# A change to a kernel

A Trainium2 kernel in raw Bass. Each change is traced through the code before it is run; then its result is given, and at the end why.

## The inputs

From the reference program:

~~~python
kernel_name = 'mk_gnn_preln_d4_gnn_r64_9f0d3f'
~~~

The reference program's inputs, by name, type and shape:

~~~text
x: float32 [50000, 128]
src: int32 [25000]
dst: int32 [25000]
edge_attr_16: float32 [25000, 16]
L0_gnn_Ws: float32 [5, 128, 128]
L0_gnn_Wes: float32 [5, 16, 128]
L0_gnn_a_srcs: float32 [5, 128]
L0_gnn_a_dsts: float32 [5, 128]
L0_gnn_a_edges: float32 [5, 128]
L0_gnn_biases: float32 [5, 128]
L0_gnn_mid_ws: float32 [3, 128, 128]
L1_gnn_W: float32 [128, 128]
L1_gnn_b_lin: float32 [128]
L1_gnn_alpha: float32 [1, 4, 64]
L1_gnn_bias: float32 [128]
L2_gnn_nbr_w: float32 [128, 128]
L2_gnn_self_w: float32 [128, 128]
L2_gnn_b: float32 [128]
L3_gnn_Ws0: float32 [128, 256]
L3_gnn_Wn0: float32 [128, 256]
L3_gnn_b0: float32 [256]
L3_gnn_Ws1: float32 [256, 256]
L3_gnn_Wn1: float32 [256, 256]
L3_gnn_b1: float32 [256]
L3_gnn_Ws2: float32 [256, 128]
L3_gnn_Wn2: float32 [256, 128]
L3_gnn_b2: float32 [128]
~~~

## The kernel

This version passes the check below. Parts that the changes do not touch are left out, as marked.

~~~python
import math
from contextlib import ExitStack
import concourse.bass as bass
from concourse import mybir
F32 = mybir.dt.float32
I32 = mybir.dt.int32
U8 = mybir.dt.uint8
ACT = mybir.ActivationFunctionType
ALU = mybir.AluOpType
AX = mybir.AxisListType.X
P = 128
D = 128
MAC = 512
K4 = MAC // P
# ... lines 15 to 18 left out
class Signals:
    SOFT = ("slot", "put", "x_in", "ns_zero", "soft")
    kept = []
    def __init__(self, nc, tag):
        self.nc, self.tag, self.stack, self.named, self.taken = nc, tag, ExitStack(), {}, 0
# ... lines 24 to 31 left out
    def end(self):
        if self.taken:
            first = min(s.num for s in self.kept)
            self.nc.gpsimd.dma_reset(range(first, first + len(self.kept)))
        for s in self.named.values():
            self.nc.gpsimd.sem_clear(s)
        self.nc.all_engine_barrier()
        self.stack.close()
def node_rows(t, g, n):
    if isinstance(g, int):
        r = min(g * MAC, n - MAC)
        return t[r:r + MAC, :].rearrange("(p k) f -> p k f", k=K4)
    v = t[0:n // MAC * MAC, :].rearrange("(g p k) f -> g p k f", p=P, k=K4)
    return v[bass.ds(g, 1)].rearrange("a p k f -> p (a k) f")
def edge_rows(t, m):
    v = t.rearrange("(m k p) f -> m p k f", p=P, k=K4)
    return v[m] if isinstance(m, int) else v[bass.ds(m, 1)].rearrange("a p k f -> p (a k) f")
def chunk(t, m, w):
    return t[:, m * w:(m + 1) * w] if isinstance(m, int) else t[:, bass.ds(m * w, w)]
class Dims:
    def __init__(self, n, e):
        self.N, self.E = n, e
        self.NM = -(-n // MAC)
        self.NM += self.NM % 2
        self.NP = self.NM * MAC
        self.EM = -(-e // MAC)
        self.ET, self.EP, self.QP = 4 * self.EM, MAC * self.EM, 2 * self.EM
        self.U = 7 if self.EM % 7 == 0 else 1
        assert n >= (self.NM - 1) * MAC and self.QP <= P
# ... lines 61 to 66 left out
def prepare_edges(nc, c, src, dst, ea):
    d, S = c.d, Signals(nc, "edges")
    QP, ET, E, NP = d.QP, d.ET, d.E, d.NP
# ... lines 70 to 72 left out
        def sb(name, shape, dt=F32):
            return st.enter_context(nc.sbuf_tensor(f"{S.tag}_{name}", shape, dt))
# ... lines 75 to 83 left out
        block = st.enter_context(nc.Block())
# ... lines 85 to 128 left out
            v.tensor_copy(dR[:], di[:]).then_inc(S("rows"), 1)
# ... lines 130 to 141 left out
            v.tensor_scalar(c.last[:, 255:256], dR[:, 255:256], nf[:], None, ALU.not_equal).then_inc(S("last"), 1)
# ... lines 143 to 188 left out
def prepare_tiles(nc, c):
    d, S = c.d, Signals(nc, "tiles")
    with ExitStack() as st:
        def sb(name, shape, dt=F32):
            return st.enter_context(nc.sbuf_tensor(f"{S.tag}_{name}", shape, dt))
# ... lines 194 to 200 left out
        block = st.enter_context(nc.Block())
# ... lines 202 to 205 left out
        def _(sp):
            def load(m, pars):
                for b in pars:
                    g = m + b
                    sp.wait_ge(S("bfree"), g + 1)
                    sp.sem_inc(S("sp_pass"), 1)
                    sp.dma_start(db[b][:], bcast(c.dstRow, g)).then_inc(S(f"d_in{b}"), 16)
                    sp.dma_start(sbc[b][:], bcast(c.srcRow, g)).then_inc(S(f"s_in{b}"), 16)
            pairs(sp, d.EM, load)
        @block.scalar
        def _(act):
            def store(m, pars):
                for b in pars:
                    g = m + b
                    act.wait_ge(S("sf_done"), g + 1)
                    act.dma_start(chunk(c.SF, g, 2 * MAC), sf[b][:]).then_inc(S(f"sf_out{b}"), 16)
                    act.wait_ge(S(f"sf_out{b}"), (g - b) * 8 + 16)
                    act.sem_inc(S("sf_free"), 1)
            pairs(act, d.EM, store)
        @block.vector
        def _(v):
# ... lines 227 to 229 left out
            def tiles(m, pars):
                for b in pars:
# ... lines 232 to 236 left out
                    for k in range(K4):
                        col = slice(k * P, (k + 1) * P)
                        v.tensor_scalar(sf[b][:, col], db[b][:, col], c.dstF[:, bass.ds(g * 4 + k, 1)], None, ALU.is_equal)
                        before = db[b][:, k * P - 1:k * P] if k else tail[1 - b][:]
# ... lines 241 to 266 left out
        def _(pool):
            pool.iota(spareI[:], pattern=[[1, 1]], base=d.NP, channel_multiplier=1).then_inc(S("spare"), 1)
    S.end()
def prepare_weights(nc, c, w):
    d, S = c.d, Signals(nc, "weights")
    QP, EL_ROWS = d.QP, 256
    qf, rem = d.E // 256, d.E % 256
    with ExitStack() as st:
        def sb(name, shape, dt=F32):
            return st.enter_context(nc.sbuf_tensor(f"{S.tag}_{name}", shape, dt))
# ... lines 277 to 288 left out
        mid = sb("mid", [P, 3, D])
        ps = st.enter_context(nc.psum_tensor("w_ps", [P, 512], F32))
        psv = st.enter_context(nc.psum_tensor("v_ps", [P, 5, 16], F32))
        block = st.enter_context(nc.Block())
# ... lines 293 to 318 left out
        def _(sp):
            for dst, src in loads:
                sp.dma_start(dst, src).then_inc(S("w_in"), 16)
            sp.wait_ge(S("ea_clear"), 1)
            ea = w["edge_attr_16"]
            sp.dma_start(eat[0:qf, :, :], ea[0:qf * 256, :].rearrange("(q j) f -> q j f", j=256)).then_inc(S("ea_in"), 16)
            if rem:
                sp.dma_start(eat[qf:qf + 1, 0:rem, :], ea[qf * 256:d.E, :].rearrange("(q j) f -> q j f", q=1)).then_inc(S("ea_in2"), 16)
        @block.gpsimd
        def _(pool):
# ... lines 329 to 332 left out
            for g in range(0, total, 64):
                n = min(64, total - g)
                pool.dma_start(c.NS.rearrange("(p a) f -> p a f", p=P)[:, g:g + n, :],
                               c.zero[:].rearrange("p (a f) -> p a f", a=1).broadcast_to([P, n, D])).then_inc(S("ns_zero"), 16)
            pool.wait_ge(S("ns_zero"), 16 * len(range(0, total, 64)))
        @block.vector
        def _(v):
            v.wait_ge(S("w_in"), 16 * len(loads))
            for l in range(5):
# ... lines 342 to 346 left out
                v.tensor_reduce(c.W0[:, l, D:D + 2], prod[:, 0:2, :], AX, ALU.add).then_inc(S("w0_ext"), 1)
            v.memset(c.W5[:, D:D + 8], 0.0)
            v.memset(c.blin[:, D:D + 8], 0.0).then_inc(S("ext_clear"), 1)
# ... lines 350 to 356 left out
            for i in range(3):
                beta = math.log(THETA / (i + 1) + 1.0)
                v.tensor_scalar(mid[:, i, :], mid[:, i, :], beta, None, ALU.mult).then_inc(S("beta_m"), 1)
                v.wait_ge(S("beta_m"), i + 1)
                v.scalar_tensor_tensor(out=c.M[:, i, :], in0=c.ident[:], scalar=1.0 - beta, in1=mid[:, i, :],
                                       op0=ALU.mult, op1=ALU.add).then_inc(S("mid"), 1)
# ... lines 363 to 367 left out
            v.tensor_copy(vbc[:], vcol[:].unsqueeze(2).broadcast_to([16, 5, P])).then_inc(S("vbc"), 1)
# ... lines 369 to 374 left out
            for l in range(5):
                if l:
                    v.wait_ge(S("el"), l)
                v.tensor_tensor(pe_prod[:], eat[:], vrow[:, l, :].unsqueeze(1).broadcast_to([P, 256, 16]), ALU.mult).then_inc(S("ea_prod"), 1)
# ... lines 379 to 381 left out
            v.tensor_scalar(c.bm[:], ps[:, 0:3], 1.0 - ALPHA, None, ALU.mult).then_inc(S("bm"), 1)
        @block.tensor
        def _(pe):
            pe.wait_ge(S("mid"), 3)
# ... lines 386 to 394 left out
class Norm:
    def __init__(self, st, nc, S, name, par):
        def sb(n, shape):
            return [st.enter_context(nc.sbuf_tensor(f"{S.tag}_{name}_{n}{i}", shape, F32)) for i in range(par)]
        self.S, self.name = S, name
        self.st, self.mv, self.ve = sb("st", [P, K4, 6]), sb("mv", [P, K4, 2]), sb("ve", [P, K4])
        self.sd, self.rs, self.nm = sb("sd", [P, K4]), sb("rs", [P, K4]), sb("nm", [P, K4])
    def stats(self, v, b, g, x):
        S, n = self.S, self.name
# ... lines 404 to 407 left out
        S, n = self.S, self.name
# ... lines 409 to 414 left out
        S, n = self.S, self.name
# ... lines 416 to 418 left out
        S, n = self.S, self.name
# ... lines 420 to 422 left out
        S, n = self.S, self.name
        v.wait_ge(S(n + "_sd"), g + 1)
        v.reciprocal(self.rs[b][:], self.sd[b][:]).then_inc(S(n + "_rs"), 1)
    def shift(self, v, b, g):
        S, n = self.S, self.name
        v.wait_ge(S(n + "_rs"), g + 1)
        v.scalar_tensor_tensor(out=self.nm[b][:], in0=self.mv[b][:, :, 0], scalar=-1.0, in1=self.rs[b][:],
                               op0=ALU.mult, op1=ALU.mult).then_inc(S(n + "_nm"), 1)
    def vector(self, v, gb, x):
        for g, b in gb:
            self.stats(v, b, g, x[b])
        for step in (self.moments, self.variance, self.recip, self.shift):
            for g, b in gb:
                step(v, b, g)
    def apply(self, act, b, g, out, x, done):
        S, n = self.S, self.name
        act.wait_ge(S(n + "_nm"), g + 1)
        for k in range(K4):
            last = act.activation(out[:, k, :], x[:, k, :], ACT.Relu, bias=self.nm[b][:, k:k + 1], scale=self.rs[b][:, k:k + 1])
        last.then_inc(done, 1)
def turn(pe, out, src, ident, done):
    for k in range(K4):
        last = pe.transpose(out[:, k * P:(k + 1) * P], src[:, k, :], ident)
    last.then_inc(done, 1)
def turn_back(pe, out, src, ident, done):
    for k in range(K4):
        last = pe.transpose(out[:, k, :], src[:, k * P:(k + 1) * P], ident)
    last.then_inc(done, 1)
def rows_of(pe, out, hT, w, done):
# ... lines 452 to 527 stand in the diff
                for l in (1, 2, 3):
                    for g, b in gb:
                        v.wait_ge(S(f"hp{l}"), g + 1)
                        v.wait_ge(S("x0s"), g + 1)
                        v.scalar_tensor_tensor(out=t[b][:], in0=hp[l][b][:, :, 0:D], scalar=1.0 - ALPHA, in1=x0s[b][:],
                                               op0=ALU.mult, op1=ALU.add).then_inc(S(f"t{l}"), 1)
                    for g, b in gb:
                        v.wait_ge(S(f"z{l}"), g + 1)
                        v.scalar_tensor_tensor(out=tT[b][:], in0=z[b][:], scalar=0.01, in1=z[b][:],
# ... lines 537 to 632 stand in the diff
        self.c, self.S = c, S
        self.low = st.enter_context(nc.sbuf_tensor(f"{S.tag}_low", [4, c.d.QP + 1], F32))
        self.zero = st.enter_context(nc.sbuf_tensor(f"{S.tag}_zero", [4, c.d.QP + 1], F32))
        self.back = st.enter_context(nc.sbuf_tensor(f"{S.tag}_back", [4, c.d.QP + 1], F32))
        self.psE = st.enter_context(nc.psum_tensor(f"{S.tag}_psE", [P, 512], F32))
        self.psC = st.enter_context(nc.psum_tensor(f"{S.tag}_psC", [P, 512], F32))
    def start(self, v):
        S = self.S
        v.memset(self.low[:], -BIG)
        v.memset(self.zero[:], 0.0)
        v.memset(self.back[:], 0.0).then_inc(S("edges_set"), 1)
        v.wait_ge(S("edges_set"), 1)
    def parts(self, kind):
        c, q = self.c, self.c.d.QP
        if kind == "sum":
            return c.contF, c.wholeF, c.runF, self.zero, 0.0, ALU.mult, ALU.add
        if kind == "max":
            return c.negF, c.negWholeF, c.negRunF, self.low, -BIG, ALU.add, ALU.max
        return c.contB, c.wholeB, c.runB, self.back, 0.0, ALU.mult, ALU.add
    def vector(self, v, name, kind, heads, out, vals):
        S, q = self.S, self.c.d.QP
# ... lines 654 to 672 left out
    def tensor(self, pe, name, kind, heads, out):
        S, q, c = self.S, self.c.d.QP, self.c
# ... lines 675 to 677 left out
        pe.transpose(self.psE[0:heads, 0:q], out[0:q, 0:heads, edge], c.ident[0:q, 0:q]).then_inc(S(name + "_end"), 1)
        pe.wait_ge(S(name + "_c"), 1)
        carried = ends[0:heads, 1:q + 1] if kind == "spread" else ends[0:heads, 0:q]
        pe.transpose(self.psC[0:q, 0:heads], carried, c.ident[0:heads, 0:heads]).then_inc(S(name + "_carry"), 1)
def edge_degrees(nc, c):
    d, S = c.d, Signals(nc, "degrees")
    q = d.QP
    with ExitStack() as st:
        def sb(name, h=1):
            return st.enter_context(nc.sbuf_tensor(f"{S.tag}_{name}", [P, h, 256], F32))
# ... lines 688 to 691 left out
        block = st.enter_context(nc.Block())
# ... lines 693 to 711 left out
        def _(pe):
# ... lines 713 to 717 left out
            for j in range(2):
                last = pe.transpose(ps[:, j, 0:q], inv[0:q, 0, j * P:(j + 1) * P], c.ident[0:q, 0:q])
            last.then_inc(S("inv_cols"), 1)
    S.end()
class Gather:
    def __init__(self, st, nc, c, S, width, dt=F32):
        self.c, self.S, self.U = c, S, c.d.U
        self.ring = [st.enter_context(nc.sbuf_tensor(f"{S.tag}_ring{j}", [P, K4, width], dt)) for j in range(self.U)]
        self.ix = [st.enter_context(nc.sbuf_tensor(f"{S.tag}_ix{j}", [P, K4], I32)) for j in range(self.U)]
    def rows(self, pool, table, idx):
        S, U = self.S, self.U
        pool.sem_inc(S("ring_free"), U)
        with pool.Fori(0, self.c.d.EM // U) as i:
            for j in range(U):
                m = i * U + j
                pool.wait_ge(S("ring_free"), m + 1)
                pool.sem_inc(S("pool_pass"), 1)
                pool.tensor_copy(self.ix[j][:], chunk(idx, m, K4)).then_inc(S("ix"), 1)
                pool.wait_ge(S("ix"), m + 1)
                pool.sem_inc(S("pool_pass"), 1)
                for k in range(K4):
                    pool.indirect_dma_start(out=self.ring[j][:, k, :], out_offset=None, in_=table,
                                            in_offset=bass.IndirectOffsetOnAxis(ap=self.ix[j][:, k:k + 1], axis=0)
                                            ).then_inc(S(f"slot{j}"), 16)
    def each(self, eng, use):
        with eng.Fori(0, self.c.d.EM // self.U) as i:
# ... lines 744 to 796 stand in the diff
        g = Gather(st, nc, c, S, table.shape[1])
        block = st.enter_context(nc.Block())
        @block.gpsimd
        def _(pool):
            g.rows(pool, table, c.idxD)
        @block.sync
        def _(sp):
            def store(m, j):
                sp.sem_inc(S("sp_pass"), 1)
                sp.dma_start(edge_rows(target, m), g.ring[j][:]).then_inc(S(f"out{j}"), 16)
            g.each(sp, store)
        @block.vector
        def _(v):
            def use(m, j):
                if scores:
                    v.tensor_copy(chunk(c.SL, m, K4), g.ring[j][:, :, D])
                    v.tensor_copy(chunk(c.SD, m, K4), g.ring[j][:, :, D + 1]).then_inc(S("cols"), 1)
                    v.wait_ge(S("cols"), m + 1)
            with v.Fori(0, d.EM // d.U) as i:
                for j in range(d.U):
                    v.wait_ge(S(f"slot{j}"), i * 64 + 64)
                    use(i * d.U + j, j)
                    v.wait_ge(S(f"out{j}"), i * 16 + 16)
                    v.sem_inc(S("ring_free"), 1)
# ... lines 821 to 830 stand in the diff
    with ExitStack() as st:
        g = Gather(st, nc, c, S, c.TW[l])
        block = st.enter_context(nc.Block())
        @block.gpsimd
        def _(pool):
            g.rows(pool, c.HP[l], c.idxS)
        @block.scalar
        def _(act):
            g.each(act, lambda m, j: act.activation(chunk(c.G, m, MAC).rearrange("p (k f) -> p k f", k=K4),
                                                    g.ring[j][:, :, 0:D], ACT.Copy).then_inc(S("g_copied"), 1))
        @block.vector
        def _(v):
            def use(m, j):
                v.tensor_copy(chunk(c.SS, m, K4 * H).rearrange("p (k h) -> p k h", h=H),
                              g.ring[j][:, :, D:D + H]).then_inc(S("s_copied"), 1)
                v.wait_ge(S("s_copied"), m + 1)
                v.wait_ge(S("g_copied"), m + 1)
                v.sem_inc(S("ring_free"), 1)
            g.each(v, use)
    S.end()
def attention(nc, c, l):
    d, S = c.d, Signals(nc, f"att{l}")
    H = 4 if l == 5 else 1
    q = d.QP
    with ExitStack() as st:
        def sb(name):
            return st.enter_context(nc.sbuf_tensor(f"{S.tag}_{name}", [P, H, 256], F32))
        s, sf, u, y, z = sb("s"), sb("sf"), sb("u"), sb("y"), sb("z")
        runs = Runs(st, nc, c, S)
        psS, psD, psL = (st.enter_context(nc.psum_tensor(f"{S.tag}_ps{n}", [P, H * 2, P], F32)) for n in "SDL")
        if H == 1:
            pad = st.enter_context(nc.psum_tensor(f"{S.tag}_pad", [P, 2, P], F32))
        block = st.enter_context(nc.Block())
# ... lines 864 to 888 left out
        def _(act):
            act.wait_ge(S("s_less"), 1)
            act.activation(s[0:q], s[0:q], ACT.Exp).then_inc(S("exp"), 1)
            act.wait_ge(S("sf_less"), 1)
            act.activation(sf[0:q], sf[0:q], ACT.Exp).then_inc(S("exp"), 1)
# ... lines 894 to 932 left out
def gat_messages(nc, c, l):
    d, S = c.d, Signals(nc, f"msg{l}")
    H = 4 if l == 5 else 1
    TW = c.TW[l]
    with ExitStack() as st:
        def two(name, shape, dt=F32):
            return [st.enter_context(nc.sbuf_tensor(f"{S.tag}_{name}{i}", shape, dt)) for i in range(2)]
        def bank(name, shape):
            return [st.enter_context(nc.psum_tensor(f"{S.tag}_{name}{i}", shape, F32)) for i in range(2)]
# ... lines 942 to 946 left out
        rows = two("rows", [P, K4, D + 8])
        ix = two("ix", [P, K4], I32)
        scrap = two("scrap", [P, 1])
        psA, psM, psR = bank("psA", [P, MAC]), bank("psM", [P, MAC]), bank("psR", [P, K4, 256])
        ln = Norm(st, nc, S, "ln", 2) if l == 4 else None
        block = st.enter_context(nc.Block())
# ... lines 953 to 956 left out
        def k4(t):
            return t[:].rearrange("p (k f) -> p k f", k=K4)
        @block.sync
        def _(sp):
            def load(m, pars):
# ... lines 962 to 964 left out
                    sp.sem_inc(S("sp_pass"), 1)
# ... lines 966 to 975 left out
        def _(pool):
            def body(m, pars):
# ... lines 978 to 984 left out
                if l == 5:
                    for b in pars:
# ... lines 987 to 989 left out
                        pool.sem_inc(S("pool_pass"), 1)
                        pool.tensor_copy(ix[b][:], chunk(c.canonI, g, K4)).then_inc(S("ix"), 1)
                        pool.wait_ge(S("ix"), g + 1)
                        pool.sem_inc(S("pool_pass"), 1)
                        for k in range(K4):
                            pool.indirect_dma_start(out=c.X2, out_offset=bass.IndirectOffsetOnAxis(ap=ix[b][:, k:k + 1], axis=0),
                                                    in_=mix[b][:, k * P:(k + 1) * P], in_offset=None, bounds_check=d.N - 1,
                                                    oob_is_err=False).then_inc(S(f"put{b}"), 16)
# ... lines 998 to 1005 left out
        def _(v):
# ... lines 1007 to 1009 left out
            def body(m, pars):
# ... lines 1011 to 1018 left out
                for b in pars:
                    g = m + b
                    v.wait_ge(S("msg"), g + 3)
                    for k in range(K4):
                        v.wait_ge(S(f"agg{(k - 1) % 4}"), g + 1)
                        before = agg[b][:, k * P - 1:k * P] if k else agg[1 - b][:, MAC - 1:MAC]
# ... lines 1025 to 1027 left out
                for b in pars:
# ... lines 1029 to 1031 left out
                        v.tensor_scalar(hT[b][:], agg[b][:], c.b0col[:], None, ALU.add).then_inc(S("x0"), 1)
                        v.wait_ge(S("x0"), g + 3)
                        v.wait_ge(S(f"x0_out{b}"), (g - b) * 8 + 16)
                        v.tensor_scalar(mix[b][:], hT[b][:], ALPHA, None, ALU.mult).then_inc(S("x0s"), 1)
# ... lines 1036 to 1039 left out
                    else:
                        v.wait_ge(S("turned"), g + 1)
                        bias = c.b4row if l == 4 else c.b5row
# ... lines 1043 to 1126 left out
        def _(pe):
            pe.sem_inc(S("msg"), 2)
            def body(m, pars):
# ... lines 1130 to 1141 left out
                if l == 0:
                    ready, base = "x0", 3
                elif l < 4:
# ... lines 1145 to 1148 left out
                    ready, base = "hT", 1
                else:
# ... lines 1151 to 1159 left out
                    ready, base = "hT", 1
# ... lines 1161 to 1167 left out
def sum_by_source(nc, c):
    d, S = c.d, Signals(nc, "bysrc")
    with ExitStack() as st:
        def two(name, shape, dt=F32):
            return [st.enter_context(nc.sbuf_tensor(f"{S.tag}_{name}{i}", shape, dt)) for i in range(2)]
        x, r, rows = two("x", [P, K4, D]), two("r", [P, K4, D]), two("rows", [P, K4, D])
# ... lines 1174 to 1178 left out
        block = st.enter_context(nc.Block())
        @block.gpsimd
        def _(pool):
            def gathers(g, b):
                pool.wait_ge(S("r"), g + 1)
                pool.sem_inc(S("pool_pass"), 1)
                pool.tensor_copy(gix[b][:], chunk(c.idxD, g, K4)).then_inc(S("gix"), 1)
                pool.wait_ge(S("gix"), g + 1)
                pool.sem_inc(S("pool_pass"), 1)
                for k in range(K4):
                    pool.indirect_dma_start(out=x[b][:, k, :], out_offset=None, in_=c.X2,
                                            in_offset=bass.IndirectOffsetOnAxis(ap=gix[b][:, k:k + 1], axis=0)
                                            ).then_inc(S(f"slot{b}"), 16)
            def adds(g, b):
                pool.wait_ge(S("summed"), g + 1)
                pool.wait_ge(S("put"), g * 64 + 16)
                pool.sem_inc(S("pool_pass"), 1)
                pool.tensor_copy(pix[b][:], chunk(c.accI, g, K4)).then_inc(S("pix"), 1)
                pool.wait_ge(S("pix"), g + 1)
                for k in range(K4):
                    pool.wait_ge(S("put"), g * 64 + k * 16 + 16)
                    pool.sem_inc(S("pool_pass"), 1)
                    pool.indirect_dma_start(out=c.NS, out_offset=bass.IndirectOffsetOnAxis(ap=pix[b][:, k:k + 1], axis=0),
                                            in_=rows[b][:, k, :], in_offset=None, bounds_check=d.NP + P - 1,
                                            oob_is_err=True, compute_op=ALU.add).then_inc(S("put"), 16)
# ... lines 1204 to 1212 left out
        def _(sp):
            def body(m, pars):
                for b in pars:
                    g = m + b
                    sp.wait_ge(S("same"), g + 1)
                    sp.sem_inc(S("sp_pass"), 1)
                    sp.dma_start(sbc[b][:], chunk(c.srcRow.rearrange("(a e) -> a e", a=1), g, MAC).broadcast_to([P, MAC])).then_inc(S(f"s_in{b}"), 16)
            pairs(sp, d.EM, body)
# ... lines 1221 to 1254 left out
            pe.sem_inc(S("rows_free"), 2)
# ... lines 1256 to 1269 left out
                    pe.sem_inc(S("rows_free"), 1)
# ... lines 1271 to 1273 left out
def nodes_sage(nc, c, out):
    d, S = c.d, Signals(nc, "sagen")
    N, NM = d.N, d.NM
    with ExitStack() as st:
        def two(name, shape, dt=F32):
            return [st.enter_context(nc.sbuf_tensor(f"{S.tag}_{name}{i}", shape, dt)) for i in range(2)]
        xin, xk, ns, r, th = two("xin", [P, K4, D]), two("xk", [P, K4, D]), two("ns", [P, K4, D]), two("r", [P, K4, D]), two("th", [P, K4, D])
        nsT, rT, nb = two("nsT", [P, MAC]), two("rT", [P, MAC]), two("nb", [P, K4, D])
# ... lines 1282 to 1284 left out
        ln0, ln1 = Norm(st, nc, S, "ln0", 2), Norm(st, nc, S, "ln1", 2)
        def bank(name):
            return [st.enter_context(nc.psum_tensor(f"{S.tag}_{name}{i}", [P, MAC], F32)) for i in range(2)]
        psT, psW, psO = bank("psT"), bank("psW"), [bank("psOa"), bank("psOb")]
        block = st.enter_context(nc.Block())
        def k4(t):
            return t[:].rearrange("p (k f) -> p k f", k=K4)
        def macros(eng, body):
            if NM // 2 - 1:
                with eng.Fori(0, NM // 2 - 1) as i:
                    body(i * 2, ((i * 2, 0), (i * 2 + 1, 1)))
            body(NM - 2, ((NM - 2, 0), (NM - 1, 1)))
        @block.gpsimd
        def _(pool):
            pool.sem_inc(S("xin_free"), 2)
# ... lines 1300 to 1303 left out
                    pool.sem_inc(S("pool_pass"), 1)
# ... lines 1305 to 1309 left out
                    pool.sem_inc(S("pool_pass"), 1)
                    pool.tensor_copy(xk[b][:], xin[b][:]).then_inc(S("xk"), 1)
                    pool.wait_ge(S("xk"), g + 1)
                    pool.sem_inc(S("xin_free"), 1)
# ... lines 1314 to 1325 left out
                        sp.sem_inc(S("sp_pass"), 1)
# ... lines 1327 to 1329 left out
                    sp.sem_inc(S("rows_free"), 1)
# ... lines 1331 to 1369 left out
            act.sem_inc(S("rows_free"), 2)
            def copies(gb, out_, src, ready, done):
                for g, b in gb:
                    act.wait_ge(S(ready), g + 1)
                    act.activation(out_[b][:], src[b][:], ACT.Copy).then_inc(S(done), 1)
# ... lines 1375 to 1447 left out
    d, S = c.d, Signals(nc, f"sage{s}")
    FI, FO = (1, 2, 2)[s], (2, 2, 1)[s]
    table = (c.R3, c.H[0], c.H[1])[s]
    with ExitStack() as st:
        def two(name, shape, dt=F32):
            return [st.enter_context(nc.sbuf_tensor(f"{S.tag}_{name}{i}", shape, dt)) for i in range(2)]
        def bank(name):
            return [st.enter_context(nc.psum_tensor(f"{S.tag}_{name}{i}", [P, MAC], F32)) for i in range(2)]
        ring, gw = two("ring", [P, K4, FI * D]), two("gw", [P, K4, FI * D])
# ... lines 1457 to 1460 left out
        hd, xd = two("hd", [P, K4, D]), two("xd", [P, K4, D])
        new = [two(f"new{o}_", [P, MAC]) for o in range(FO)]
        rows = two("rows", [P, K4, FO * D])
        scrap = two("scrap", [P, 1])
        psA, psO = [bank("psA0"), bank("psA1")], [bank("psO0"), bank("psO1")]
        block = st.enter_context(nc.Block())
        n_in = 16 * (2 if s == 0 else 3 if s == 1 else 4)
        stores = [f"new_out{o}_" for o in range(FO)] + ["rows_out"] if s < 2 else []
        def k4(t):
            return t[:].rearrange("p (k f) -> p k f", k=K4)
# ... lines 1471 to 1476 left out
                    pool.sem_inc(S("pool_pass"), 1)
                    pool.tensor_copy(gix[b][:], chunk(c.idxS, g, K4)).then_inc(S("gix"), 1)
                    pool.wait_ge(S("gix"), g + 1)
                    pool.sem_inc(S("pool_pass"), 1)
# ... lines 1481 to 1489 left out
                    pool.sem_inc(S("pool_pass"), 1)
                    pool.tensor_copy(six[b][:], chunk(c.canonI, g, K4)).then_inc(S("six"), 1)
                    pool.wait_ge(S("six"), g + 1)
                    pool.sem_inc(S("pool_pass"), 1)
# ... lines 1494 to 1519 left out
                    sp.sem_inc(S("sp_pass"), 1)
# ... lines 1521 to 1659 left out
    rows = d.N + d.EP
    c.TW = [D + 2] * 5 + [D + 8]
    with ExitStack() as st:
        def sb(name, shape, dt=F32):
            return st.enter_context(nc.sbuf_tensor(name, shape, dt))
        def dram(name, shape, dt=F32):
            return nc.dram_tensor(name, shape, dt).ap()
        c.HP = [dram(f"hp_table{l}", (rows, c.TW[l])) for l in range(6)]
        c.X2 = out if stop < 4 else dram("x2_table", (d.N, D))
# ... lines 1669 to 1671 left out
        c.POS = dram("slot_table", (d.NP, 1), I32)
        c.dstRow, c.srcRow = dram("dst_row", (d.EP,)), dram("src_row", (d.EP,))
        c.SF = dram("same_dst_tiles", (P, d.EM * 2 * MAC), U8)
        c.XD = dram("x_of_dst", (d.EP, D))
        c.X0T = dram("x0_of_dst_T", (P, d.EP))
        c.HT = [dram("h1_of_dst_T", (2 * P, d.EP)), dram("h2_of_dst_T", (2 * P, d.EP))]
        c.ident, c.upper, c.zero = sb("ident", [P, P]), sb("upper", [P, P]), sb("zero", [P, D])
        c.contF, c.contB, c.negF = sb("contF", [P, 4, 256]), sb("contB", [P, 4, 256]), sb("negF", [P, 4, 256])
        c.runF, c.runB, c.negRunF = sb("runF", [P, 256]), sb("runB", [P, 256]), sb("negRunF", [P, 256])
        c.last, c.negLast = sb("last", [P, 256]), sb("negLast", [P, 256])
# ... lines 1682 to 1684 left out
        c.canonI, c.idxD, c.idxS, c.accI, c.slotI = (sb(n, [P, d.ET], I32) for n in ("canonI", "idxD", "idxS", "accI", "slotI"))
        c.SS, c.SD, c.SL, c.AL, c.AF = (sb(n, [P, d.ET * 4]) for n in ("score_src", "score_dst", "score_self", "alpha", "alpha_self"))
        c.W0, c.W5, c.M = sb("W0", [P, 5, D + 2]), sb("W5", [P, D + 8]), sb("M", [P, 3, D])
        c.b0row, c.b4row, c.b5row, c.blin = sb("b0row", [P, D]), sb("b4row", [P, D]), sb("b5row", [P, D]), sb("blin", [P, D + 8])
        c.b0col, c.bm = sb("b0col", [P, 1]), sb("bm", [P, 3])
# ... lines 1690 to 1694 left out
        Signals.kept = [st.enter_context(nc.semaphore(f"soft_dma{i}")) for i in range(12)]
# ... lines 1696 to 1730 left out
~~~

## The check

Each version is built for the chip and then run in the instruction-level simulator with its race detector on. The run must end, and the outputs must be finite and agree with the reference within bounds. A version can fail by a data race, a semaphore race, a deadlock, NaN or inf, wrong values, a read of memory that it has not written, or a refusal by the build. The simulator fills memory that was never written with NaN and refuses most reads of bytes that still belong to an earlier tile.

## Change 1, to the kernel above

~~~diff
--- before.py
+++ after.py
@@ -452,76 +452,175 @@
     for k in range(K4):
         last = pe.matmul(out[:, k, 0:w.shape[1]], hT[:, k * P:(k + 1) * P], w, start=True, stop=True)
     last.then_inc(done, 1)
+FLY = 4
+def node_groups(eng, nm, body):
+    full = (nm - 2) // FLY
+    rest = list(range(full * FLY, nm))
+    if full:
+        with eng.Fori(0, full) as i:
+            body([(i * FLY + b, b) for b in range(FLY)])
+    body([(g, b) for b, g in enumerate(rest)])
+def node_groups_ahead(eng, nm, body):
+    full = (nm - 2) // FLY
+    rest = [(g, b) for b, g in enumerate(range(full * FLY, nm))]
+    if full > 1:
+        with eng.Fori(0, full - 1) as i:
+            body([(i * FLY + b, b) for b in range(FLY)], [(i * FLY + FLY + b, b) for b in range(FLY)])
+    if full:
+        body([((full - 1) * FLY + b, b) for b in range(FLY)], rest)
+    body(rest, [])
+def first_group(nm):
+    return [(b, b) for b in range(FLY if (nm - 2) // FLY else nm)]
+def store_rows(sp, S, nm, n, table, g, b, buf, stores):
+    if isinstance(g, int) and g == nm - 1:
+        before = (b - 1) % FLY
+        sp.wait_ge(S(f"st{before}"), ((g - 1 - before) // FLY) * stores * 16 + 16 * n)
+    sp.sem_inc(S("sp_pass"), 1)
+    sp.dma_start(table, buf).then_inc(S(f"st{b}"), 16)
+def pool_alone(pool, c, issue, take, settle):
+    U, n = c.d.U, c.d.EM // c.d.U
+    for j in range(U):
+        issue(j, j)
+    if n > 1:
+        with pool.Fori(1, n) as i:
+            for j in range(U):
+                take(i * U - U + j, j, i - 1)
+            for j in range(U):
+                settle(i * U - U + j, j, i - 1)
+                issue(i * U + j, j)
+    for j in range(U):
+        take((n - 1) * U + j, j, n - 1)
+    for j in range(U):
+        settle((n - 1) * U + j, j, n - 1)
+class PoolJobs:
+    def __init__(self, st, nc, c, S, width=D):
+        self.c, self.S = c, S
+        def sb(name, shape, dt):
+            return [st.enter_context(nc.sbuf_tensor(f"{S.tag}_{name}{j}", shape, dt)) for j in range(c.d.U)]
+        self.ix, self.val = sb("pj_ix", [P, K4], I32), sb("pj_val", [P, K4], I32)
+        self.got = sb("pj_got", [P, K4], I32)
+        self.ring = sb("pj_ring", [P, K4, width], F32)
+        self.base, self.ixs = [0] * c.d.U, 0
+    def gate(self, pool):
+        pool.sem_inc(self.S("pool_pass"), 1)
+    def stage(self, pool, out_in, m):
+        S, n = self.S, len(out_in)
+        for out, src in out_in:
+            pool.tensor_copy(out[:], chunk(src, m, K4)).then_inc(S("pj_ix"), 1)
+        pool.wait_ge(S("pj_ix"), m * n + n + self.ixs)
+        self.gate(pool)
+    def landed(self, pool, j, r, each):
+        pool.wait_ge(self.S(f"slot{j}"), r * each + each + self.base[j])
+        self.gate(pool)
+    def finish(self, copies, each):
+        U, n = self.c.d.U, self.c.d.EM // self.c.d.U
+        self.ixs += copies * self.c.d.EM
+        for j in range(U):
+            self.base[j] += n * each
+    def slots_out(self, pool):
+        c, S, d = self.c, self.S, self.c.d
+        def issue(m, j):
+            self.stage(pool, ((self.ix[j], c.canonI), (self.val[j], c.slotI)), m)
+            for k in range(K4):
+                pool.indirect_dma_start(out=c.POS, out_offset=bass.IndirectOffsetOnAxis(ap=self.ix[j][:, k:k + 1], axis=0),
+                                        in_=self.val[j][:, k:k + 1], in_offset=None, bounds_check=d.N - 1,
+                                        oob_is_err=False).then_inc(S(f"slot{j}"), 16)
+        pool_alone(pool, c, issue, lambda m, j, r: None, lambda m, j, r: self.landed(pool, j, r, 64))
+        self.finish(2, 64)
+    def slots_in(self, pool, tmp):
+        c, S = self.c, self.S
+        def issue(m, j):
+            self.stage(pool, ((self.ix[j], c.idxS),), m)
+            for k in range(K4):
+                pool.indirect_dma_start(out=self.got[j][:, k:k + 1], out_offset=None, in_=c.POS,
+                                        in_offset=bass.IndirectOffsetOnAxis(ap=self.ix[j][:, k:k + 1], axis=0)
+                                        ).then_inc(S(f"slot{j}"), 16)
+        def take(m, j, r):
+            self.landed(pool, j, r, 64)
+            pool.tensor_copy(chunk(tmp, m, K4), self.got[j][:]).then_inc(S("pj_taken"), 1)
+        def settle(m, j, r):
+            pool.wait_ge(S("pj_taken"), m + 1)
+            self.gate(pool)
+        pool_alone(pool, c, issue, take, settle)
+        self.finish(1, 64)
+        pool.tensor_copy(c.idxS[:], tmp[:]).then_inc(S("pj_slots"), 1)
+        pool.wait_ge(S("pj_slots"), 1)
+        self.gate(pool)
+    def dst_rows(self, pool, table, target):
+        c, S = self.c, self.S
+        def issue(m, j):
+            self.stage(pool, ((self.ix[j], c.idxD),), m)
+            for k in range(K4):
+                pool.indirect_dma_start(out=self.ring[j][:, k, :], out_offset=None, in_=table,
+                                        in_offset=bass.IndirectOffsetOnAxis(ap=self.ix[j][:, k:k + 1], axis=0)
+                                        ).then_inc(S(f"slot{j}"), 16)
+        def take(m, j, r):
+            pool.wait_ge(S(f"slot{j}"), r * 80 + 64 + self.base[j])
+            self.gate(pool)
+            pool.dma_start(edge_rows(target, m), self.ring[j][:]).then_inc(S(f"slot{j}"), 16)
+        pool_alone(pool, c, issue, take, lambda m, j, r: self.landed(pool, j, r, 80))
+        self.finish(1, 80)
 def nodes_gat(nc, c, x):
     d, S = c.d, Signals(nc, "gatn")
     N, NM = d.N, d.NM
     with ExitStack() as st:
-        def two(name, shape, dt=F32):
-            return [st.enter_context(nc.sbuf_tensor(f"{S.tag}_{name}{i}", shape, dt)) for i in range(2)]
-        xin, xk, r = two("xin", [P, K4, D]), two("xk", [P, K4, D]), two("r", [P, K4, D])
-        x0, x0s, t = two("x0", [P, K4, D]), two("x0s", [P, K4, D]), two("t", [P, K4, D])
-        rT, tT, z = two("rT", [P, MAC]), two("tT", [P, MAC]), two("z", [P, MAC])
-        hp = [two(f"hp{l}_", [P, K4, c.TW[l]]) for l in range(6)]
-        x1, x1b, x2 = two("x1", [P, K4, D]), two("x1b", [P, K4, D]), two("x2", [P, K4, D])
-        ln0, ln1 = Norm(st, nc, S, "ln0", 2), Norm(st, nc, S, "ln1", 2)
-        psR = [st.enter_context(nc.psum_tensor(f"{S.tag}_psR{i}", [P, K4, 256], F32)) for i in range(2)]
-        psT = [st.enter_context(nc.psum_tensor(f"{S.tag}_psT{i}", [P, MAC], F32)) for i in range(2)]
-        psM = [st.enter_context(nc.psum_tensor(f"{S.tag}_psM{i}", [P, MAC], F32)) for i in range(2)]
+        def each(name, shape, dt=F32):
+            return [st.enter_context(nc.sbuf_tensor(f"{S.tag}_{name}{i}", shape, dt)) for i in range(FLY)]
+        xin, r, x0, x0s = each("xin", [P, K4, D]), each("r", [P, K4, D]), each("x0", [P, K4, D]), each("x0s", [P, K4, D])
+        rT, tT, z = each("rT", [P, MAC]), each("tT", [P, MAC]), each("z", [P, MAC])
+        hp = [each(f"hp{l}_", [P, K4, c.TW[l]]) for l in range(6)]
+        x1, x2 = each("x1", [P, K4, D]), each("x2", [P, K4, D])
+        t = x0
+        tmp = st.enter_context(nc.sbuf_tensor(f"{S.tag}_tmp", [P, d.ET], I32))
+        jobs = PoolJobs(st, nc, c, S)
+        ln0, ln1 = Norm(st, nc, S, "ln0", FLY), Norm(st, nc, S, "ln1", FLY)
+        psR = [st.enter_context(nc.psum_tensor(f"{S.tag}_psR{i}", [P, MAC], F32)) for i in range(FLY)]
+        psT = [st.enter_context(nc.psum_tensor(f"{S.tag}_psT{i}", [P, MAC], F32)) for i in range(FLY)]
         block = st.enter_context(nc.Block())
-        def macros(eng, body):
-            pairs_n = NM // 2 - 1
-            if pairs_n:
-                with eng.Fori(0, pairs_n) as i:
-                    body(i * 2)
-            body(NM - 2)
+        def k4(q):
+            return q[:].rearrange("p (k f) -> p k f", k=K4)
+        def ext(q, n):
+            return q[:, 0:K4 * n].rearrange("p (k f) -> p k f", k=K4)
+        def row(t_, n=D):
+            return t_[:].unsqueeze(1).broadcast_to([P, K4, n])
         @block.gpsimd
         def _(pool):
-            def body(m):
-                for g, b in ((m, 0), (m + 1, 1)):
-                    pool.wait_ge(S("xin_free"), g + 1)
-                    pool.sem_inc(S("pool_pass"), 1)
-                    pool.dma_start(xin[b][:], node_rows(x, g, N)).then_inc(S(f"x_in{b}"), 16)
-                for g, b in ((m, 0), (m + 1, 1)):
-                    pool.wait_ge(S("r"), g + 1)
-                    pool.wait_ge(S("xk_free"), g + 1)
-                    pool.sem_inc(S("pool_pass"), 1)
-                    pool.tensor_copy(xk[b][:], xin[b][:]).then_inc(S("xk"), 1)
-                    pool.wait_ge(S("xk"), g + 1)
-                    pool.sem_inc(S("xin_free"), 1)
-            pool.sem_inc(S("xin_free"), 2)
-            macros(pool, body)
+            jobs.slots_out(pool)
+            jobs.slots_in(pool, tmp)
+            jobs.dst_rows(pool, x, c.XD)
         @block.sync
         def _(sp):
-            def body(m):
+            def load(gb):
+                for g, b in gb:
+                    sp.wait_ge(S("x1"), g + 1)
+                    sp.sem_inc(S("sp_pass"), 1)
+                    sp.dma_start(xin[b][:], node_rows(x, g, N)).then_inc(S(f"x_load{b}"), 16)
+            def body(gb, ahead):
                 for l in range(6):
-                    for g, b in ((m, 0), (m + 1, 1)):
+                    if l == 5:
+                        load(ahead)
+                    for g, b in gb:
                         sp.wait_ge(S(f"hp{l}"), g + 1)
-                        if isinstance(g, int) and g == NM - 1:
-                            sp.wait_ge(S("st0"), ((NM - 1) // 2) * 112 + 16 * (l + 1))
-                        sp.sem_inc(S("sp_pass"), 1)
-                        sp.dma_start(node_rows(c.HP[l][0:N, :], g, N), hp[l][b][:]).then_inc(S(f"st{b}"), 16)
-                for g, b in ((m, 0), (m + 1, 1)):
+                        store_rows(sp, S, NM, l + 1, node_rows(c.HP[l][0:N, :], g, N), g, b, hp[l][b][:], 7)
+                for g, b in gb:
                     sp.wait_ge(S("x2"), g + 1)
-                    if isinstance(g, int) and g == NM - 1:
-                        sp.wait_ge(S("st0"), ((NM - 1) // 2) * 112 + 112)
-                    sp.sem_inc(S("sp_pass"), 1)
-                    sp.dma_start(node_rows(c.X2[0:N, :], g, N), x2[b][:]).then_inc(S(f"st{b}"), 16)
-                for g, b in ((m, 0), (m + 1, 1)):
-                    sp.wait_ge(S(f"st{b}"), (g - b) * 56 + 112)
+                    store_rows(sp, S, NM, 7, node_rows(c.X2[0:N, :], g, N), g, b, x2[b][:], 7)
+                for g, b in gb:
+                    sp.wait_ge(S(f"st{b}"), (g - b) * (112 // FLY) + 112)
                     sp.sem_inc(S("rows_free"), 1)
-            macros(sp, body)
+            load(first_group(NM))
+            node_groups_ahead(sp, NM, body)
         @block.vector
         def _(v):
-            v.sem_inc(S("xk_free"), 2)
-            v.sem_inc(S("psR_free"), 2)
-            def body(m):
-                gb = ((m, 0), (m + 1, 1))
-                for g, b in gb:
-                    v.wait_ge(S(f"x_in{b}"), (g - b) * 8 + 16)
+            v.sem_inc(S("x1"), FLY)
+            v.sem_inc(S("hp5_free"), FLY)
+            def body(gb):
+                for g, b in gb:
+                    v.wait_ge(S(f"x_load{b}"), (g - b) * (16 // FLY) + 16)
                 ln0.vector(v, gb, xin)
                 for g, b in gb:
                     v.wait_ge(S("hp0"), g + 1)
-                    v.tensor_tensor(x0[b][:], hp[0][b][:, :, 0:D], c.b0row[:].unsqueeze(1).broadcast_to([P, K4, D]), ALU.add).then_inc(S("x0"), 1)
+                    v.tensor_tensor(x0[b][:], hp[0][b][:, :, 0:D], row(c.b0row), ALU.add).then_inc(S("x0"), 1)
                 for g, b in gb:
                     v.wait_ge(S("x0"), g + 1)
                     v.tensor_scalar(x0s[b][:], x0[b][:], ALPHA, None, ALU.mult).then_inc(S("x0s"), 1)
@@ -537,96 +636,92 @@
                                                op0=ALU.mult, op1=ALU.max).then_inc(S(f"h{l}"), 1)
                 for g, b in gb:
                     v.wait_ge(S("hp4"), g + 1)
-                    v.tensor_tensor(x1[b][:], hp[4][b][:, :, 0:D], c.b4row[:].unsqueeze(1).broadcast_to([P, K4, D]), ALU.add).then_inc(S("x1a"), 1)
+                    v.tensor_tensor(x1[b][:], hp[4][b][:, :, 0:D], row(c.b4row), ALU.add).then_inc(S("x1a"), 1)
                 for g, b in gb:
                     v.wait_ge(S("x1a"), g + 1)
-                    v.wait_ge(S("xk"), g + 1)
-                    v.tensor_tensor(x1[b][:], x1[b][:], xk[b][:], ALU.add).then_inc(S("x1"), 1)
-                for g, b in gb:
-                    v.wait_ge(S("x1"), g + 1)
-                    v.sem_inc(S("xk_free"), 1)
+                    v.tensor_tensor(x1[b][:], x1[b][:], xin[b][:], ALU.add).then_inc(S("x1"), 1)
+                for g, b in gb:
+                    v.wait_ge(S("x1"), g + 1 + FLY)
                 ln1.vector(v, gb, x1)
                 for g, b in gb:
-                    v.tensor_tensor(x1b[b][:], x1[b][:], c.b5row[:].unsqueeze(1).broadcast_to([P, K4, D]), ALU.add).then_inc(S("x1b"), 1)
-                for g, b in gb:
                     v.wait_ge(S("rows5"), g + 1)
-                    v.wait_ge(S("rows_free"), g + 1)
-                    v.tensor_tensor(hp[5][b][:], psR[b][:, :, 0:D + 8], c.blin[:].unsqueeze(1).broadcast_to([P, K4, D + 8]), ALU.add).then_inc(S("hp5"), 1)
+                    v.tensor_tensor(hp[5][b][:, :, 0:D], k4(psR[b]), row(c.blin[:, 0:D]), ALU.add)
+                    v.tensor_tensor(hp[5][b][:, :, D:D + 8], ext(psT[b], 8), c.blin[:, D:D + 8].unsqueeze(1).broadcast_to([P, K4, 8]),
+                                    ALU.add).then_inc(S("hp5"), 1)
                 for g, b in gb:
                     v.wait_ge(S("hp5"), g + 1)
-                    v.sem_inc(S("psR_free"), 1)
-                    v.wait_ge(S("x1b"), g + 1)
-                    v.tensor_tensor(x2[b][:], hp[5][b][:, :, 0:D], x1b[b][:], ALU.add).then_inc(S("x2"), 1)
-            macros(v, body)
+                    v.sem_inc(S("hp5_free"), 1)
+                    v.tensor_tensor(x2[b][:], hp[5][b][:, :, 0:D], row(c.b5row), ALU.add).then_inc(S("x2a"), 1)
+                for g, b in gb:
+                    v.wait_ge(S("x2a"), g + 1)
+                    v.tensor_tensor(x2[b][:], x2[b][:], x1[b][:], ALU.add).then_inc(S("x2"), 1)
+            node_groups(v, NM, body)
         @block.scalar
         def _(act):
-            act.sem_inc(S("rows_free"), 2)
+            act.sem_inc(S("rows_free"), FLY)
             def copies(gb, out, src, ready, done):
                 for g, b in gb:
                     act.wait_ge(S(ready), g + 1)
-                    act.activation(out[b], src[b], ACT.Copy).then_inc(S(done), 1)
-            def body(m):
-                gb = ((m, 0), (m + 1, 1))
+                    act.activation(out[b][:], src[b][:], ACT.Copy).then_inc(S(done), 1)
+            def row_copies(gb, l):
+                for g, b in gb:
+                    act.wait_ge(S(f"rows{l}"), g + 1)
+                    act.activation(hp[l][b][:, :, 0:D], k4(psR[b]), ACT.Copy)
+                    act.activation(hp[l][b][:, :, D:D + 2], ext(psT[b], 2), ACT.Copy).then_inc(S(f"hp{l}"), 1)
+            def body(gb):
                 for g, b in gb:
                     ln0.root(act, b, g)
                 for g, b in gb:
                     ln0.apply(act, b, g, r[b], xin[b], S("r"))
-                copies(gb, [q[:] for q in rT], [q[:] for q in psT], "rTp", "rT")
+                copies(gb, rT, psT, "rTp", "rT")
                 for g, b in gb:
                     act.wait_ge(S("rows_free"), g + 1)
                 for l in range(4):
-                    copies(gb, [q[:] for q in hp[l]], [q[:, :, 0:D + 2] for q in psR], f"rows{l}", f"hp{l}")
+                    row_copies(gb, l)
                     if l == 0:
-                        copies(gb, [q[:] for q in rT], [q[:] for q in psT], "x0Tp", "x0T")
+                        copies(gb, rT, psT, "x0Tp", "x0T")
                     else:
-                        copies(gb, [q[:] for q in rT], [q[:] for q in psT], f"tTp{l}", f"tT{l}")
+                        copies(gb, rT, psT, f"tTp{l}", f"tT{l}")
                         for g, b in gb:
                             act.wait_ge(S(f"mid{l}"), g + 1)
-                            act.activation(z[b][:], psM[b][:], ACT.Identity, bias=c.bm[:, l - 1:l]).then_inc(S(f"z{l}"), 1)
-                copies(gb, [q[:] for q in hp[4]], [q[:, :, 0:D + 2] for q in psR], "rows4", "hp4")
+                            act.activation(z[b][:], psR[b][:], ACT.Identity, bias=c.bm[:, l - 1:l]).then_inc(S(f"z{l}"), 1)
+                row_copies(gb, 4)
                 for g, b in gb:
                     ln1.root(act, b, g)
                 for g, b in gb:
                     ln1.apply(act, b, g, r[b], x1[b], S("r1"))
-                copies(gb, [q[:] for q in rT], [q[:] for q in psT], "r1Tp", "r1T")
-            macros(act, body)
+                copies(gb, rT, psT, "r1Tp", "r1T")
+            node_groups(act, NM, body)
         @block.tensor
         def _(pe):
-            def body(m):
-                gb = ((m, 0), (m + 1, 1))
+            def project(gb, ready, src, w, n, done):
+                for g, b in gb:
+                    pe.wait_ge(S(ready), g + 1)
+                    for k in range(K4):
+                        pe.matmul(k4(psR[b])[:, k, :], src[b][:, k * P:(k + 1) * P], w[:, 0:D], start=True, stop=True)
+                        last = pe.matmul(ext(psT[b], n)[:, k, :], src[b][:, k * P:(k + 1) * P], w[:, D:D + n], start=True, stop=True)
+                    last.then_inc(S(done), 1)
+            def turns(gb, ready, src, done):
+                for g, b in gb:
+                    pe.wait_ge(S(ready), g + 1)
+                    turn(pe, psT[b], src[b], c.ident[:], S(done))
+            def body(gb):
                 for g, b in gb:
                     pe.wait_ge(S("r"), g + 1)
+                    pe.wait_ge(S("hp5_free"), g + 1)
                     turn(pe, psT[b], r[b], c.ident[:], S("rTp"))
-                for g, b in gb:
-                    pe.wait_ge(S("rT"), g + 1)
-                    pe.wait_ge(S("psR_free"), g + 1)
-                    rows_of(pe, psR[b], rT[b], c.W0[:, 0, :], S("rows0"))
-                for g, b in gb:
-                    pe.wait_ge(S("x0"), g + 1)
-                    turn(pe, psT[b], x0[b], c.ident[:], S("x0Tp"))
+                project(gb, "rT", rT, c.W0[:, 0, :], 2, "rows0")
+                turns(gb, "x0", x0, "x0Tp")
                 for l in (1, 2, 3):
-                    for g, b in gb:
-                        pe.wait_ge(S("x0T" if l == 1 else f"h{l - 1}"), g + 1)
-                        pe.wait_ge(S(f"hp{l - 1}"), g + 1)
-                        rows_of(pe, psR[b], rT[b] if l == 1 else tT[b], c.W0[:, l, :], S(f"rows{l}"))
-                    for g, b in gb:
-                        pe.wait_ge(S(f"t{l}"), g + 1)
-                        turn(pe, psT[b], t[b], c.ident[:], S(f"tTp{l}"))
+                    project(gb, "x0T" if l == 1 else f"h{l - 1}", rT if l == 1 else tT, c.W0[:, l, :], 2, f"rows{l}")
+                    turns(gb, f"t{l}", t, f"tTp{l}")
                     for g, b in gb:
                         pe.wait_ge(S(f"tT{l}"), g + 1)
-                        pe.matmul(psM[b][:], c.M[:, l - 1, :], rT[b][:], start=True, stop=True).then_inc(S(f"mid{l}"), 1)
-                for g, b in gb:
-                    pe.wait_ge(S("h3"), g + 1)
-                    pe.wait_ge(S("hp3"), g + 1)
-                    rows_of(pe, psR[b], tT[b], c.W0[:, 4, :], S("rows4"))
-                for g, b in gb:
-                    pe.wait_ge(S("r1"), g + 1)
-                    turn(pe, psT[b], r[b], c.ident[:], S("r1Tp"))
-                for g, b in gb:
-                    pe.wait_ge(S("r1T"), g + 1)
-                    pe.wait_ge(S("hp4"), g + 1)
-                    rows_of(pe, psR[b], rT[b], c.W5[:], S("rows5"))
-            macros(pe, body)
+                        pe.matmul(psR[b][:], c.M[:, l - 1, :], rT[b][:], start=True, stop=True).then_inc(S(f"mid{l}"), 1)
+                project(gb, "h3", tT, c.W0[:, 4, :], 2, "rows4")
+                turns(gb, "r1", r, "r1Tp")
+                project(gb, "r1T", rT, c.W5[:], 8, "rows5")
+            node_groups(pe, NM, body)
     S.end()
 class Runs:
     def __init__(self, st, nc, c, S):
@@ -744,53 +839,6 @@
             for j in range(self.U):
                 eng.wait_ge(self.S(f"slot{j}"), i * 64 + 64)
                 use(i * self.U + j, j)
-def scatter_slots(nc, c):
-    d, S = c.d, Signals(nc, "slots")
-    U = d.U
-    with ExitStack() as st:
-        ix = [st.enter_context(nc.sbuf_tensor(f"{S.tag}_ix{j}", [P, K4], I32)) for j in range(U)]
-        val = [st.enter_context(nc.sbuf_tensor(f"{S.tag}_val{j}", [P, K4], I32)) for j in range(U)]
-        block = st.enter_context(nc.Block())
-        @block.vector
-        def _(v):
-            v.sem_inc(S("free"), U)
-            with v.Fori(0, d.EM // U) as i:
-                for j in range(U):
-                    v.wait_ge(S(f"put{j}"), i * 64 + 64)
-                    v.sem_inc(S("free"), 1)
-        @block.gpsimd
-        def _(pool):
-            with pool.Fori(0, d.EM // U) as i:
-                for j in range(U):
-                    m = i * U + j
-                    pool.wait_ge(S("free"), m + 1)
-                    pool.sem_inc(S("pool_pass"), 1)
-                    pool.tensor_copy(ix[j][:], chunk(c.canonI, m, K4)).then_inc(S("ix"), 1)
-                    pool.tensor_copy(val[j][:], chunk(c.slotI, m, K4)).then_inc(S("ix"), 1)
-                    pool.wait_ge(S("ix"), m * 2 + 2)
-                    pool.sem_inc(S("pool_pass"), 1)
-                    for k in range(K4):
-                        pool.indirect_dma_start(out=c.POS, out_offset=bass.IndirectOffsetOnAxis(ap=ix[j][:, k:k + 1], axis=0),
-                                                in_=val[j][:, k:k + 1], in_offset=None, bounds_check=d.N - 1,
-                                                oob_is_err=False).then_inc(S(f"put{j}"), 16)
-    S.end()
-def gather_slots(nc, c):
-    d, S = c.d, Signals(nc, "slotg")
-    with ExitStack() as st:
-        g = Gather(st, nc, c, S, 1, I32)
-        tmp = st.enter_context(nc.sbuf_tensor(f"{S.tag}_tmp", [P, d.ET], I32))
-        block = st.enter_context(nc.Block())
-        @block.gpsimd
-        def _(pool):
-            g.rows(pool, c.POS, c.idxS)
-        @block.vector
-        def _(v):
-            def use(m, j):
-                v.tensor_copy(chunk(tmp, m, K4), g.ring[j][:, :, 0]).then_inc(S("ring_free"), 1)
-            g.each(v, use)
-            v.wait_ge(S("ring_free"), d.EM + d.U)
-            v.tensor_copy(c.idxS[:], tmp[:]).then_inc(S("idx"), 1)
-    S.end()
 def rows_of_dst(nc, c, tag, table, target, scores=False):
     d, S = c.d, Signals(nc, tag)
     with ExitStack() as st:
@@ -821,10 +869,7 @@
     S.end()
 def edge_setup(nc, c, x):
     edge_degrees(nc, c)
-    scatter_slots(nc, c)
-    gather_slots(nc, c)
     rows_of_dst(nc, c, "hp0d", c.HP[0][0:c.d.N, :], c.HP[0][c.d.N:, :], scores=True)
-    rows_of_dst(nc, c, "xd", x, c.XD)
 def gather_sources(nc, c, l):
     d, S = c.d, Signals(nc, f"src{l}")
     H = 4 if l == 5 else 1
~~~

### Trace

**Step 1, the hunks.**
- New helpers `node_groups`, `node_groups_ahead`, `first_group` and `store_rows` run groups of `FLY = 4` macros.
- New `pool_alone` and `PoolJobs` put the slot scatter, slot gather and XD gather on Pool, using semaphores `slot{j}`, `pj_ix`, `pj_taken` and `pj_slots`.
- `nodes_gat` gets four buffers of each kind. `xk` and `x1b` go, and `t` aliases `x0`. `psR` and `psT` become four [P,512] tensors each, and `psM` goes. Input loads move to sync under `x_load{b}`.
- Vector, scalar and tensor bodies are rewritten. Extra columns go to `psT`, the mid product to `psR`, and `hp5_free` replaces `psR_free`.
- `scatter_slots`, `gather_slots` and the `xd` call are removed.

**Step 2, groups.** `NM` is even.
- NM=20: full=18//4=4, rest=16..19, b=0..3.
- NM=22: full=5, rest=20,21.
- NM=4: full=0, rest=0..3.

The rest is 2 or 4, so b never reaches 4. The ahead form visits full-1 groups in the loop, then the last full group with `rest`, then `rest`. The groups match on every engine.

**Step 3, counts.** `x_load{b}` waits `(g - b) * 4 + 16`: 16 for g=0..3, 32 for g=4..7, 80 for g=16. One load per b and group fits. `st{b}` gets seven stores per group and waits `(g-b)*28+112`: 112, 224, and 560 at g=16.

In `store_rows` with NM=20, g=19, b=3, before=2: (18-2)//4=4, giving 448+16n. Exactly n stores of the rest group on `st2` have been issued by then, so the full count is awaited and no later DMA can fill it. The assert `n >= (self.NM - 1) * MAC` confines the overlap to g=18. With NM=22, g=21, b=1, before=0: 20//4=5, 560+16n. This also fits.

**Step 4, can a load overwrite a live `xin`?** The vector engine raises `x1` by 4 first. Loads 0..3 wait 1..4. Load 4 waits 5, met by the `x1` add of g=0, the last reader of `xin[0]`. ScalarE's `ln0.apply` read is earlier through r, rows0 and hp4. `load(ahead)` stands before the hp5 store wait, and `x1` needs nothing further from sync, so no cycle forms. The vector wait `g + 1 + FLY` includes the initial 4.

**Step 5, PSUM.** Each of the eight tensors is 2 KiB, eight banks exactly; `psM` is gone. The Trainium skill's PSUM page allows no two engines in one bank and quadrant at a time, so both reuse chains are followed.
- `psT[b]`: turn r; the copy gives `rT`; `project` waits `rT` and writes the ext columns. ScalarE copies them, raising hp0. Vector waits hp0 before x0, and `turns` waits x0. `x0T` is the last read before rows1. Each t{l} waits hp{l}. The r1 turn follows hp4 in ScalarE order. rows5 waits `r1T`.
- `psR[b]`: rows0 is read before hp0, and rows1 waits the later `x0T`. mid{l} waits tT{l}, which ScalarE issues after hp{l}. rows{l+1} waits h{l}, which follows z{l}. The next group's first turn waits `hp5_free`: 4 initially, so g=4 needs vector's hp5 for g=0, after both PSUM reads.

No cover was lost with `psR_free`: `hp5_free` replaces it, and the chains above cover PE's dropped hp waits.

**Step 6, do start flags damage neighbours?** Four slices in one bank each use `start=True, stop=True`. The PSUM page says the start clears bits, not data, and nothing accumulates here. Four slices of 8 end at column 32. Outputs are fp32. Vector's hp5 additions each have one PSUM input.

**Step 7, the alias `t = x0`.** Vector writes `t[b]` after hp1 and x0s. hp1 follows rows1, issued by PE behind the x0 turn; x0s has finished reading. The t2 write follows hp2, hence PE's t1 turn. The next x0 write follows all of these. `rT` is rewritten as x0T after x0Tp, behind rows0; as tT1 behind rows1; as tT2 behind mid1. `tT` at h2 follows rows2. `r` at ln1 follows rTp, and the next ln0 write follows r1Tp.

**Step 8, the removed `rows_free` wait on vector.** ScalarE waits `rows_free >= g+1` before hp0: 4 for free, so g=4 needs all seven stores of g=0. Vector's hp5 and x2 writes depend on rows5, which depends on later ScalarE work, so the order is inherited. Vector's own reads of hp0..hp4 precede x2, which sync waited for.

**Step 9, Norm buffers.** `nm` and `rs` of ln0 are rewritten after vector waited hp0 and later of the previous group, past `apply`. Those of ln1 are rewritten after rows5, past r1. The bodies of `stats` and `root` are left out, but their printed callers pass g and b consistently.

**Step 10, Pool counts.** Take U=7, EM=7n.
- `pj_ix`: scatter m*2+2, ending at 14n; gather m+1+14n; dst m+1+21n. `finish` adds 2·EM, then EM.
- `slot{j}`: r*64+64; then base 64n; then base 128n with r*80+64 and r*80+80. First dst trip: 128n+64, then 128n+80.

`take` waits for all four gathers before the store joins the same semaphore, so one full multiple is awaited each time. U=1 works too.

**Step 11, Pool hazards.** `ix` and `val` are rewritten only after `landed`. `got[j]` is regathered after `pj_taken >= m+1`. All scatters land before the first POS gather. `tmp` is complete and waited before the copy into `c.idxS`; every read of the old idxS is already waited through `pj_ix`. XD stores land in the last settles. Between Pool's copies each core reads its own partitions, so the GPSIMD cross-core warning does not bite there; the offsets of the indirect DMAs are behind the `pj_ix` wait. Seven slots fit the twelve kept semaphores; sync's `x_load` is rightly not one of the SOFT names.

**Step 12, program order.** The jobs now run before `edge_degrees` and hp0d. Printed hp0d reads idxD, not idxS. They need canonI, slotI, idxD and idxS, so `prepare_edges` must precede `nodes_gat`; the main sequence and the inside of `edge_degrees` are left out.

**Step 13, space.** Nine four-fold 2 KiB buffers (`xin`, `r`, `x0`, `x0s`, `rT`, `tT`, `z`, `x1`, `x2`) take 73,728 bytes; the hp tables take 4*(5*2080+2176)=50,304; the ring takes 14,336 at U=7, and Norm about 1.5 KB. That is about 140 KB plus `tmp`, against roughly 74 KB before. Resident tables printed come to some tens of KB. About 208 KiB is usable by the SBUF page. `c.G`, written by ScalarE as EM*2 KiB, has no printed allocation, so the total cannot be formed. This is the main residue.

**Step 14, weighing.** No race, cycle or miscount appears. The riskiest new access is PE's reuse of `psT[b]` and `psR[b]` across groups, closed by `pe.wait_ge(S("hp5_free"), g + 1)`; next is the alias of t, closed by `v.wait_ge(S(f"hp{l}"), g + 1)`. The forecast is a pass, with a build refusal over space as the leading alternative.

Verdict before the run: it passes the check (chance of passing: 77 in 100).

### Result

The version passed the check.

## Why change 1 passed

A near version failed with a semaphore race:

~~~text
SemaphoreRace: DVE (I-2293) waits for semaphore $191 gatn_x1 >= 16, which can be met part-way through SP (I-1920) (incremented it to 20): on hardware the wait may pass before all of it has landed.
~~~

From that version to this one:

~~~diff
--- before.py
+++ after.py
@@ -595,5 +595,5 @@
                     sp.wait_ge(S("x1"), g + 1)
                     sp.sem_inc(S("sp_pass"), 1)
-                    sp.dma_start(xin[b][:], node_rows(x, g, N)).then_inc(S(f"x{b}"), 16)
+                    sp.dma_start(xin[b][:], node_rows(x, g, N)).then_inc(S(f"x_load{b}"), 16)
             def body(gb, ahead):
                 for l in range(6):
@@ -617,5 +617,5 @@
             def body(gb):
                 for g, b in gb:
-                    v.wait_ge(S(f"x{b}"), (g - b) * (16 // FLY) + 16)
+                    v.wait_ge(S(f"x_load{b}"), (g - b) * (16 // FLY) + 16)
                 ln0.vector(v, gb, xin)
                 for g, b in gb:
~~~

The easiest break was in the names that the new loads wait on. `x1` is already a compute semaphore: `v.sem_inc(S("x1"), FLY)` raises it to 4, vector's `x1` add raises it by 1 per macro, and sync waits on it before each load.

The near version signalled the loads with `S(f"x{b}")`. At b=1 that is the same `S("x1")`.

The message fits exactly. Vector waits for (1-1)*4+16 = 16, while the start value 4 plus the load's 16 gives 20. With 4 already present, 16 is reached after 12 of the DMA's 16. The Trainium skill's DMA page says only the full increment means that all data landed, so `xin[1]` could be read too early.

At b=2, `x{b}` is likewise `x2`, the semaphore of the finished rows.

This version keeps the load counts apart with `.then_inc(S(f"x_load{b}"), 16)` and `v.wait_ge(S(f"x_load{b}"), (g - b) * (16 // FLY) + 16)`. One DMA per group feeds each `x_load{b}`, so 16 and 32 are full counts. The reuse of `xin[b]` stays guarded by `sp.wait_ge(S("x1"), g + 1)`, which now counts only the initial 4 and the adds. The rule comes from the message and the DMA page; the collision comes from the code.

On a chip. No chip run of this version is shown, and a pass in the simulator leaves that open.

The trace in hindsight. Steps 3 and 4 decided the point: 16 for g=0..3, 32 for g=4..7, 80 for g=16, and load 4 waiting for `x1` at 5. All recount correctly. Neither step asked whether the formatted load name could equal an existing semaphore such as `x1`, which is what the near version broke.

Step 13 rested on unprinted allocations: the printed new buffers, without `tmp` and the small index buffers of `PoolJobs`, give 73,728 + 50,304 + 14,336 + 1,536 = 139,904 bytes, and the build's success settles the doubt over space. Step 12 rested on the left-out main sequence, and step 9 on the left-out bodies of Norm; the pass settles both for the simulator.

To carry over. When a change gives a DMA a semaphore name formatted from a buffer index, expand it for every index and compare it with every other name in the same `Signals`. A compute increment on that semaphore that a wait does not count, ordered neither after the wait nor after the DMA's increments, can let the wait pass before the DMA's full 16 has arrived.
